# A change to a kernel

A Trainium2 kernel in raw Bass. Each change is traced through the code before it is run; then its result is given, and at the end why.

## The inputs

From the reference program:

~~~python
kernel_name = 'mk_conv_preact_d4_conv_nchw256_r2_aa28fd'
~~~

The reference program's inputs, by name, type and shape:

~~~text
x: float32 [2, 128, 48, 48]
L0_conv_W_cat: float32 [45, 128, 3, 3]
L0_conv_W_scale: float32 [128, 768, 1, 1]
L0_conv_gamma: float32 [128]
L0_conv_beta: float32 [128]
L1_conv_codebook: float32 [8192, 128]
L2_conv_Wk: float32 [1152, 128]
L2_conv_bk: float32 [1152]
L3_conv_off1_w: float32 [18, 128, 3, 3]
L3_conv_off1_b: float32 [18]
L3_conv_dw1: float32 [128, 128, 3, 3]
L3_conv_gn1_s: float32 [128]
L3_conv_gn1_b: float32 [128]
L3_conv_off2_w: float32 [18, 128, 3, 3]
L3_conv_off2_b: float32 [18]
L3_conv_dw2: float32 [128, 128, 3, 3]
L3_conv_gn2_s: float32 [128]
L3_conv_gn2_b: float32 [128]
~~~

## The kernel

This version passes the check below. Parts that the changes do not touch are left out, as marked.

~~~python
from contextlib import ExitStack
import numpy as np
import concourse.bass as bass
from concourse import mybir
P = 128
B, H, W = 2, 48, 48
HW = H * W
N = B * HW
WP = W + 2
HP = H + 2
PADDED = HP * WP
EPS = 1e-5
ROWS = 8
CH = ROWS * W
NCH = H // ROWS
TPC = CH // P
# ... lines 17 to 24 left out
GROUPS = 8
PER = CODES // P // GROUPS
PX = 512
ROW = P + 1
NPX = N // PX
# ... lines 30 to 36 left out
def bc(ap, n):
    return ap.unsqueeze(len(ap.shape)).to_broadcast([*ap.shape, n])
# ... lines 39 to 42 left out
class Tools:
    def __init__(self, nc):
        self.nc, self.n = nc, 0
    def sb(self, ctx, name, shape, dt=F32):
        self.n += 1
        return ctx.enter_context(self.nc.sbuf_tensor(f"{name}_{self.n}", shape, dt))
    def ps(self, ctx, name, shape, dt=F32):
        self.n += 1
        return ctx.enter_context(self.nc.psum_tensor(f"{name}_{self.n}", shape, dt))
    def sem(self, ctx, name):
        self.n += 1
        return ctx.enter_context(self.nc.semaphore(f"{name}_{self.n}"))
# ... lines 55 to 57 left out
    def wait_ge(self, sem, value):
        self.eng.wait_ge(sem, value)
        self.eng.sem_inc(self.spare, 1)
class Chain:
    def __init__(self, eng, sem):
        self.eng, self.sem, self.n = eng, sem, 0
# ... lines 64 to 67 left out
class ImageNorm:
    PS = 2
# ... lines 70 to 88 left out
    def dve_moments(self, dve, src, wait=lambda q: None):
        for q in range(NCH):
            wait(q)
            last = dve.bn_stats(self.stats[:, q, :], src[:, q * CH:(q + 1) * CH])
# ... lines 93 to 97 left out
    def pe(self, pe, use, gmat, ps):
        pe.wait_ge(self.moments_ready, use + 1)
        pe.matmul(ps, gmat, self.mv[:], start=True, stop=True).then_inc(self.group_ready, 1)
# ... lines 101 to 104 left out
    def dve_group(self, dve, use, ps):
# ... lines 106 to 108 left out
        self.chained(dve, dve.tensor_copy(gg[:], ps))
# ... lines 110 to 112 left out
    def dve_scale(self, dve, use, gn=None):
# ... lines 114 to 127 left out
    def dve_affine(self, dve, use, ps, gn=None):
        self.dve_group(dve, use, ps)
        self.dve_scale(dve, use, gn)
class Depthwise:
    PS = ImageNorm.PS + TAPS
    def __init__(self, tools, ctx, a, x, xpad, gm32):
# ... lines 134 to 138 left out
        self.norm = ImageNorm(tools, ctx)
# ... lines 140 to 147 left out
    def pe_norm(self, pe, b, ps):
        self.norm.pe(pe, b, self.gm32, ps[:, 0:2])
    def pe_kernels(self, pe, b, ps):
        pe.wait_ge(self.loaded, 32)
        pe.wait_ge(self.pooled_ready, b + 1)
        for k in range(TAPS):
            mm = pe.matmul(ps[:, 2 + k:3 + k], self.wk[:, k, :], self.pooled[:], start=True, stop=True)
# ... lines 155 to 160 left out
    def dve_norm(self, dve, b, ps):
        self.norm.dve_group(dve, b, ps[:, 0:2])
# ... lines 163 to 169 left out
    def dve_kernels(self, dve, b, ps):
        dve.wait_ge(self.kern_ready, b + 1)
        self.norm.chained(dve, dve.tensor_tensor(self.kern[:], ps[:, 2:2 + TAPS], self.bk[:], ALU.add))
# ... lines 173 to 191 left out
class Opening:
# ... lines 193 to 222 left out
    def half(self, b, h):
        to = self.xpad[:, b * PADDED:(b + 1) * PADDED].rearrange("p (r w) -> p r w", w=WP)
        rows = slice(h * H // 2, (h + 1) * H // 2)
        return (to[:, 1 + rows.start:1 + rows.stop, 1:W + 1],
                self.x[:, b, rows.start * W:rows.stop * W].rearrange("p (r w) -> p r w", w=W))
    def dve(self, dve, ps):
        chain = Chain(dve, self.step)
        var, tmp, scale = self.var[:], self.tmp[:], self.scale[:]
        for b in range(B):
            dve.wait_ge(self.x_in[b], 16)
            for q in range(NCH):
                last = dve.bn_stats(self.stats[:, b, q, :], self.x[:, b, q * CH:(q + 1) * CH])
# ... lines 235 to 242 left out
        chain(dve.tensor_copy(self.gg.rearrange("p b m -> p (b m)"), ps))
# ... lines 244 to 259 left out
    def pe(self, pe, ps):
        pe.wait_ge(self.gm_in, 16)
        pe.wait_ge(self.moments_ready, 1)
        pe.matmul(ps, self.gm32, self.moments.rearrange("p b m -> p (b m)"), start=True, stop=True)\
# ... lines 264 to 276 left out
def guidance(nc, tools, xpad, w_guide, ident, ident_b, a_sel, b_sel, wta, wtb, opening, beside):
    SLOTS, M = 2, B * TPC
    with ExitStack() as ctx:
        gps = [tools.ps(ctx, "g_ps", [P, 512])[:, 0:CH] for _ in range(SLOTS)]
        gtp = [tools.ps(ctx, "gt_ps", [P, 512])[:, 0:CH] for _ in range(SLOTS)]
        wap = [tools.ps(ctx, "wa_ps", [P, 1024], BF16)[0:3 * NA, 0:B * CH] for _ in range(SLOTS)]
        wbp = [tools.ps(ctx, "wb_ps", [P, 1024], BF16)[0:3 * TAPS, 0:B * CH] for _ in range(SLOTS)]
        gsb = tools.sb(ctx, "g_sb", [P, SLOTS, CH])
# ... lines 285 to 299 left out
        STEPS = 7
# ... lines 301 to 310 left out
        def _(pe):
            def conv(r, s):
# ... lines 313 to 315 left out
                for t in range(TAPS):
                    for b in range(B):
                        at = b * PADDED + r * (ROWS * WP) + (t // 3) * WP + t % 3
                        win = xpad[:, bass.ds(at, ROWS * WP)].rearrange("p (r w) -> p r w", w=WP)[:, :, 0:W]
                        mm = pe.matmul(gps[s][b * NGP:(b + 1) * NGP, :], w_guide[:, t, :], win,
# ... lines 321 to 328 left out
            def turn_back(r, s):
                pe.wait_ge(split_done, 1 + r + 1)
                pe.wait_ge(saved, r + 1)
                for b in range(B):
                    for t in range(TPC):
                        w = w3[:, s, B * t + b].rearrange("p k n -> p (k n)")
                        at = slice(b * CH + t * P, b * CH + (t + 1) * P)
# ... lines 336 to 352 left out
        def _(act):
            def save(r, s):
                act.wait_ge(conv_done, r + 1)
                act.wait_ge(turned, r + 1)
                act.copy(gsb[:, s, :], gps[s]).then_inc(g_saved, 1)
# ... lines 358 to 360 left out
            def keep(r, s):
                act.wait_ge(back, SLOTS + r + 1)
                for to, ps in ((wta, wap[s]), (wtb, wbp[s])):
                    cp = act.copy(to.rearrange("p (b n) -> p b n", b=B)[:, :, r * CH:(r + 1) * CH],
                                  ps.rearrange("p (b n) -> p b n", b=B))
# ... lines 366 to 380 left out
        def _(dve):
# ... lines 382 to 384 left out
            for sel, identities in (a_sel, b_sel):
                dve.tensor_copy(sel[:], bc(identities[:], P)).then_inc(cast, 1)
# ... lines 387 to 389 left out
            for r in range(NCH):
# ... lines 391 to 398 left out
                dve.tensor_tensor(e[:, s].rearrange("p (m n) k -> p m n k", m=M), g,
                                  bc(mx.rearrange("p (m n) -> p m n", m=M), TAPS), ALU.subtract).then_inc(shifted, 1)
# ... lines 401 to 404 left out
                chained(4, dve.tensor_tensor(res.rearrange("p m (n k) -> p (m n) k", k=TAPS), e[:, s],
                                             bc(den[:], TAPS), ALU.mult))
                dve.wait_ge(back, r + 1)
                high, mid, low = (w3[:, s, :, :, n] for n in range(3))
# ... lines 409 to 411 left out
                dve.tensor_tensor(low, res[:], mid, ALU.subtract).then_inc(split_done, 1)
# ... lines 413 to 452 left out
def branches(nc, tools, x, xpad, wta, wtb, sel_a, sel_b, w_scale, y, stats, xy, between, beside):
# ... lines 454 to 467 left out
    with ExitStack() as ctx:
        spread = [tools.ps(ctx, "spread", [P, 2, 512]) for _ in range(SPREADS)]
        yps = tools.ps(ctx, "y_ps", [P, 2, 512])
        buf = {way: [tools.sb(ctx, f"prod_{way}", [P, 2 * ROWS * W]) for _ in range(slots)]
               for way, slots in (("acc", ACCS), ("pool", POOLS), ("pe", DIRECTS))}
        xy_each = tools.sb(ctx, "xy_each", [P, 2 * CH])
# ... lines 474 to 487 left out
        def _(pe):
# ... lines 489 to 491 left out
            with pe.Fori(0, B) as b:
# ... lines 493 to 503 left out
                def start_chunk(q):
                    pe.wait_ge(y_free, b * CHUNKS + q + 1)
                    for j in range(2):
                        v = xpad[:, bass.ds(b * PADDED + ((2 * q + j) * ROWS + 1) * WP, ROWS * WP)]
                        pe.matmul(yps[:, j, 0:CH].rearrange("p (r w) -> p r w", w=W), w_scale[:, 0, :],
                                  v.rearrange("p (r w) -> p r w", w=WP)[:, :, 1:W + 1], start=True, stop=False,
                                  skip_group_check=True)
                def add_op(n, last):
# ... lines 512 to 518 left out
                    for h, hr, rows, row, bank in pieces(o):
                        src = product(n)[:, (h * o["half"] + hr) * cols:(h * o["half"] + hr + rows) * cols]
                        dst = yps[:, bank, 0:CH].rearrange("p (r w) -> p r w", w=W)[
# ... lines 522 to 541 left out
        def _(dve):
            def chunk_moments(b, q, j):
                if j < 2:
                    at = b * NCH + 2 * q + j
                    dve.bn_stats(stats.rearrange("p q s -> p (q s)")[:, bass.ds(at * 6, 6)], y[:, bass.ds(at * CH, CH)])
                else:
                    at = b * HW + 2 * q * CH
                    dve.scalar_tensor_tensor(xy_each[:], y[:, bass.ds(at, 2 * CH)], 1.0, x_flat[:, bass.ds(at, 2 * CH)],
# ... lines 550 to 596 left out
        def _(act):
            def save(m):
                act.wait_ge(y_ready, m + 1)
                to = y[:, m * 2 * CH:(m + 1) * 2 * CH].rearrange("p (h n) -> p h n", h=2)
                act.copy(to, yps[:, :, 0:CH]).then_inc(y_free, 1)
# ... lines 602 to 631 left out
def last_moments(dve, x_flat, y, stats, xy, each, b):
    for q in range(NCH - 2, NCH):
        dve.bn_stats(stats[:, b * NCH + q, :], y[:, b * HW + q * CH:b * HW + (q + 1) * CH])
    v = slice(b * HW + (NCH - 2) * CH, (b + 1) * HW)
    at = b * (NCH // 2) + NCH // 2 - 1
    return dve.scalar_tensor_tensor(each, y[:, v], 1.0, x_flat[:, v], ALU.mult, ALU.mult, accum_out=xy[:, at:at + 1])
class Between:
    FIRST = 512
    def __init__(self, tools, ctx, x, y, stats, xy, moments, gb, gm32):
# ... lines 641 to 656 left out
        self.low = tools.sem(ctx, "first_low")
# ... lines 658 to 661 left out
        chain = Chain(dve, self.step)
# ... lines 663 to 667 left out
    def dve(self, dve, ps, each, z, zh, zl):
        chain = Chain(dve, self.step)
        chain.n = self.EARLY_STEPS
# ... lines 671 to 701 left out
        first = self.x[:, 0:self.FIRST]
        chain(dve.scalar_tensor_tensor(first, self.y[:, 0:self.FIRST], s, first, ALU.mult, ALU.add))
        gmean, gsquare = self.gg[:, :, 0], self.gg[:, :, 1]
        dve.wait_ge(self.group_ready, 1)
        chain(dve.tensor_copy(self.gg.rearrange("p b m -> p (b m)"), ps))
# ... lines 707 to 718 left out
        chain(dve.tensor_scalar(z, first, scale[:, 0:1], self.first_shift[:, 0:1], ALU.mult, ALU.add))
        dve.wait_ge(self.high, 1)
        dve.tensor_tensor(zl, z, zh, ALU.subtract).then_inc(self.low, 1)
        chain(dve.scalar_tensor_tensor(self.shift[:], gmean, -1.0, scale, ALU.mult, ALU.mult))
        dve.sem_inc(self.shifts, 1)
    def pe(self, pe, ps):
        pe.wait_ge(self.moments_ready, 1)
        pe.matmul(ps, self.gm32, self.mom.rearrange("p b m -> p (b m)"), start=True, stop=True)\
            .then_inc(self.group_ready, 1)
        pe.wait_ge(self.high, 1)
        pe.wait_ge(self.low, 1)
# ... lines 730 to 737 left out
    def pool(self, pool, early, places):
# ... lines 739 to 743 left out
        v = slice(self.FIRST, N)
# ... lines 745 to 761 left out
class CodeSplit:
    SLOTS = 2
    def __init__(self, nc, tools, ctx, a, ch, cl):
# ... lines 765 to 768 left out
        self.low = tools.sem(ctx, "low_ready")
    def sp(self, sp):
        for g in range(GROUPS):
            s = g % self.SLOTS
            if g >= self.SLOTS:
                sp.wait_ge(self.low, g - self.SLOTS + 1)
            sp.dma_start(self.ct[:, s, :], self.a["codes_t"][:, g, :]).then_inc(self.ct_in[s], 16)
    def pool(self, pool):
        for g in range(GROUPS):
# ... lines 778 to 781 left out
            pool.tensor_tensor(self.cl[g], self.ct[:, s, :], self.ch[g], ALU.subtract).then_inc(self.low, 1)
class CodeRows:
    SLOTS = 2
    def __init__(self, nc, tools, ctx, a, nc2, code_rows):
# ... lines 786 to 792 left out
        self.halved = tools.sem(ctx, "halved")
# ... lines 794 to 819 left out
    def act_all(self, act):
        act.mul(self.nc2, self.c2[:], -0.5).then_inc(self.halved, 1)
        act.wait_ge(self.halved, 1)
TABLE_PAD = W + 1
CORNERS = 4
JOBS = 2 * B
ITILES = TILES // B
OFF_COLS, OFF_PARTS = 32, 4
EARLY = -(-HW // PX)
# ... lines 829 to 834 left out
def code_views(region):
    high, low = [], []
    for g in range(GROUPS):
        pair, n = region[:, g // 2 * 2 * PER * P:(g // 2 + 1) * 2 * PER * P], PER * P // 2
        high.append(pair[:, g % 2 * n:(g % 2 + 1) * n].bitcast(BF16))
        low.append(pair[:, (2 + g % 2) * n:(3 + g % 2) * n].bitcast(BF16))
    return high, low
def finale(nc, tools, a, code_rows, x, xpad, ident, gm32, gm8, nc2, depthwise, between, places, out):
    PXT, STEPS = PX // P, GROUPS // 2
# ... lines 844 to 851 left out
    QUAD = CORNERS * P
    M = ITILES * TAPS
    APART = 2
    BY_SCALAR = 2, 3, 4
    LEAD_STORES = 2
    HALVES = [slice(h * HW // 2, (h + 1) * HW // 2) for h in range(2)]
# ... lines 858 to 860 left out
    zh_late, zl_late = (r.bitcast(BF16) for r in carve(region_code[:, CODES:], [PX * (NPX - EARLY) // 2] * 2))
    z_early, zh_early, zl_early = carve(region_early, [PX * EARLY, PX * EARLY // 2, PX * EARLY // 2])
    zh_early, zl_early = zh_early.bitcast(BF16), zl_early.bitcast(BF16)
    x_flat = x.rearrange("p b n -> p (b n)")
    def chunk_of(early, late, n):
        return early[:, n * PX:(n + 1) * PX] if n < EARLY else late[:, (n - EARLY) * PX:(n - EARLY + 1) * PX]
    def z_places(a, c):
        if c <= EARLY * PX:
            return [v[:, a:c] for v in (z_early, zh_early, zl_early)]
        return [v[:, a - EARLY * PX:c - EARLY * PX] for v in (z_late, zh_late, zl_late)]
    with ExitStack() as ctx:
        y0 = tools.sb(ctx, "y_first", [P, HW])
        m0, m1, runs = carve(region_max, [PXT * GROUPS * P] * 2 + [4 * PX])
        maxima = [m.rearrange("p (u g) -> p u g", u=PXT) for m in (m0, m1)]
        r = carve(runs, [PX] * 4)
        run = [r[0:2], r[2:4]]
        z_late, zt, zq, delta, c0, c1 = carve(region_late, [PX * (NPX - EARLY), PXT * ROW, PX, PX, PER * ROW, PER * ROW])
        zt, zq = (v.rearrange("p (u c) -> p u c", u=PXT) for v in (zt, zq))
        cand = [c0, c1]
        best = tools.sb(ctx, "best", [P, PXT, 8])
        block_id = tools.sb(ctx, "block_id", [P, PXT, 8], U32)
        block_code = tools.sb(ctx, "block_code", [P, PXT], U32)
        fine = tools.sb(ctx, "fine", [P, PXT, PER])
        fine_best = tools.sb(ctx, "fine_best", [P, PXT, 8])
        fine_id = tools.sb(ctx, "fine_id", [P, PXT, 8], U32)
        code = tools.sb(ctx, "code", [P, PXT], U32)
        pos, low, entry, side, wt0, wt1, ix0, ix1, base, wo0, wo1, off_sum, bo0, bo1, gn0, gn1, osb, xt = carve(
            region_lead, [2 * M, 2 * M, M, 4 * M, CORNERS * M, CORNERS * M, M, M, 2 * M,
                          TAPS * OFF_COLS, TAPS * OFF_COLS, 2 * TAPS, 1, 1, 2, 2, CH, NCH * CH])
# ... lines 890 to 894 left out
        xc = tools.sb(ctx, "x_chunk", [P, CH])
# ... lines 896 to 900 left out
        quads = [r[:, at:at + gathered].rearrange("p (k q) -> p k q", k=TAPS) for r, at in (
            (region_early, 0), (region_code, 0), (region_code, gathered), (region_max, 0), (region_late, 0))]
        SLOTS = len(quads)
        early_quads = (xt[:, 0:4 * QUAD], region_early[:, gathered:gathered + QUAD], y1_quads)
        def cand_of(n, u):
            return last_cand[u] if n == NPX else cand[u % 2]
        def cand_sem(n, u):
            if n < NPX:
                return cand_in[u % 2], 16 * (2 * (n - 1) + u // 2 + 1)
            return cand_in[u], 16 * (2 * (NPX - 1) + 1 if u < 2 else 1)
        def slot(T):
            return T if T < 2 else (T - 1) % SLOTS
        def quad(T, k):
            if T != APART:
                return quads[slot(T)][:, k, :]
            at = 0 if k < 4 else 4 if k == 4 else 5
            return early_quads[(k > 3) + (k > 4)][:, (k - at) * QUAD:(k - at + 1) * QUAD]
        def landed(T):
            return early_in if T == APART else quads_in[slot(T)]
        def by_dve(T):
            return T - sum(t < T for t in BY_SCALAR)
        def quads_of(T):
            return 16 * TAPS * (1 if T < 3 else (T - 1) // SLOTS + 1)
        tap0, t2 = carve(runs, [TAPS * P, 3 * P])
        turned_x = [t0, t1, t2]
        w_tap = [v.rearrange("p (t o) -> p t o", t=TAPS) for v in (tap0, tap1)]
        y = [y0[:], y1]
        table = [nc.dram_tensor(f"corners{j}", [TABLE_PAD + HW, CORNERS, P], F32).ap() for j in range(JOBS)]
        norm_ = ImageNorm(tools, ctx)
# ... lines 930 to 945 stand in the diff
        dve_took = tools.sem(ctx, "dve_took")
        turned = tools.sem(ctx, "runs_turned")
        kept = tools.sem(ctx, "maxima_kept")
        zt_turned = tools.sem(ctx, "zt_turned")
        zt_ready = tools.sem(ctx, "zt_ready")
        ones_ready = tools.sem(ctx, "ones_ready")
        block_coded = tools.sem(ctx, "block_coded")
        coded = tools.sem(ctx, "coded")
        max_done = tools.sem(ctx, "max_done")
        found = tools.sem(ctx, "found")
        cand_in = [tools.sem(ctx, "cand_in") for _ in range(4)]
        multiplied = tools.sem(ctx, "multiplied")
        summed = tools.sem(ctx, "summed")
        sel_step = tools.sem(ctx, "sel_step")
        zq_in = tools.sem(ctx, "zq_in")
        zq_turned = tools.sem(ctx, "zq_turned")
        delta_ready = tools.sem(ctx, "delta_ready")
        x_added = tools.sem(ctx, "x_added")
        zeroed = tools.sem(ctx, "zeroed")
        chunk_ready = tools.sem(ctx, "chunk_ready")
        x_turned = tools.sem(ctx, "x_turned")
        x_saved = tools.sem(ctx, "x_saved")
        ends_stored = tools.sem(ctx, "table_ends_stored")
        stored = tools.sem(ctx, "table_stored")
        conv_done = tools.sem(ctx, "off_conv_done")
        off_saved = tools.sem(ctx, "off_saved")
        off_turned = tools.sem(ctx, "off_turned")
        pos_ready = tools.sem(ctx, "pos_ready")
        corner_step = tools.sem(ctx, "corner_step")
        index_ready = tools.sem(ctx, "index_ready")
        quads_in = [tools.sem(ctx, "quads_in") for _ in range(SLOTS)]
# ... lines 977 to 982 stand in the diff
        mixed = tools.sem(ctx, "mixed")
        y_saved = tools.sem(ctx, "y_saved")
        relued = tools.sem(ctx, "relued")
        added = tools.sem(ctx, "added")
        out_stored = tools.sem(ctx, "out_stored")
        dve_spare = tools.sem(ctx, "dve_spare")
        pool_spare = tools.sem(ctx, "pool_spare")
        loads = [(base, a["base"][:, 0:ITILES].rearrange("p t k -> p (t k)")), (off_sum, a["off_sum"])] + [
            (to[s], a[f"{name}{s + 1}"]) for s in range(2)
            for to, name in ((w_off, "w_off"), (b_off, "b_off"), (gn, "gn"))]
        loaded = tools.sem(ctx, "weights_loaded")
        tap_in = [tools.sem(ctx, "tap_in") for _ in range(2)]
        block = ctx.enter_context(nc.Block())
        def search_steps(step):
            for n in range(NPX):
                for s in range(STEPS):
                    step(n, s)
        def jobs(norm, prepare, tile, finish=lambda j: None, late=False):
            def double(k, r, c):
                nxt = k + 1 < JOBS
                if nxt and not late:
                    prepare(k + 1, c, "turn")
                tile(k, r, 0)
                if nxt and not late:
                    prepare(k + 1, c + 1, "x")
# ... lines 1008 to 1015 left out
            for k in range(1, JOBS):
                nxt = k + 1 < JOBS
# ... lines 1018 to 1047 left out
            norm(JOBS + 1)
# ... lines 1049 to 1052 left out
        def stored_by(j):
            return 16 * CORNERS * (1 + LEAD_STORES + NCH * j)
# ... lines 1055 to 1060 left out
        def _(pe):
            def turn(S, h):
                pe.wait_ge(dve_took, BY_DVE * (S + 1) - 1 + h)
                pe.wait_ge(kept, 2 * S + h)
                for u in range(PXT):
                    mm = pe.transpose(turn_ps[:, u, :], run[S % 2][h][:, u * P:(u + 1) * P], ident)
                mm.then_inc(turned, 1)
            def turn_z(n):
                pe.wait_ge(delta_ready, n)
                z = chunk_of(z_early, z_late, n - 1)
                for u in range(PXT):
                    mm = pe.transpose(z_ps[:, u, :], z[:, u * P:(u + 1) * P], ident)
                mm.then_inc(zt_turned, 1)
            def turn_zq(n):
                pe.wait_ge(zq_in, 16 * PXT * n)
                for u in range(PXT):
                    mm = pe.transpose(z_ps[:, u, :], zq[:, u, :], ident)
# ... lines 1078 to 1081 left out
                for t in range(TPC):
                    at = (TPC * c + t) * P
                    mm = pe.transpose(xtp[:, t, :], y0[:, at:at + P], ident)
                mm.then_inc(x_turned, 1)
            def offset_conv(j, r, to):
                for t in range(TAPS):
                    g = t % OFF_PARTS
                    mm = pe.matmul(to[g * OFF_COLS:(g + 1) * OFF_COLS, :], w_off[j // B][:, t, :], window(j % B, r, t),
                                   start=t < OFF_PARTS, stop=t + OFF_PARTS >= TAPS)
                mm.then_inc(conv_done, 1)
            def lead_conv(r):
                pe.wait_ge(loaded, 16 * len(loads))
                pe.wait_ge(relued, 2)
                pe.wait_ge(x_saved, 1 + NCH)
                pe.wait_ge(off_saved, 1 + r)
                pe.wait_ge(pos_ready, 1 + r)
                offset_conv(0, r, off_lead)
            def prepare(j, r, part):
                C = chunk_no(j, r)
                if part == "x":
                    pe.wait_ge(chunk_ready, C + 1)
                    pe.wait_ge(x_saved, C + 1)
                    pe.wait_ge(pos_ready, C + 1)
                    for t in range(TPC):
                        mm = pe.transpose(xtp[:, t, :], xc[:, t * P:(t + 1) * P], ident)
                    mm.then_inc(x_turned, 1)
                elif part == "conv":
                    pe.wait_ge(off_saved, C + 1)
                    offset_conv(j, r, off_ps)
                else:
                    pe.wait_ge(off_saved, C + 2)
                    pe.wait_ge(pos_ready, C + 1)
                    for t in range(TPC):
                        mm = pe.matmul(otp[:, t, 0:2 * TAPS], osb[:, t * P:(t + 1) * P], off_sum,
                                       start=True, stop=True)
                    mm.then_inc(off_turned, 1)
            def lead(n, s, k):
                at = n - L0, s, k
                if at == (0, 0, 13):
                    depthwise.pe_norm(pe, 0, lead_ps)
                if at == (0, 1, 6):
                    depthwise.pe_kernels(pe, 0, lead_ps)
                if at == (1, 0, 3):
                    norm_.pe(pe, 0, gm32, lead_ps[:, 0:ImageNorm.PS])
                for c, when in enumerate(((1, 0, 12), (1, 1, 1), (1, 1, 3), (1, 1, 5), (1, 1, 7), (1, 1, 12))):
                    if at == when:
                        turn_x(c)
                for r, conv_at, turn_at in ((0, (1, 1, 15), (1, 2, 4)), (1, (2, 0, 3), (2, 0, 14))):
                    if at == conv_at:
                        lead_conv(r)
                    if at == turn_at:
                        prepare(0, r, "turn")
            def step(n, s):
                S = n * STEPS + s
                if S == STEPS:
                    pe.wait_ge(between.rest, between.DONE)
                for k in range(NPR):
                    last = LAST[k]
                    if last >= BY_ACT:
                        pe.wait_ge(dve_took, BY_DVE * S + last - BY_ACT + 1)
                    elif last >= 0:
                        pe.wait_ge(act_took, BY_ACT * S + last + 1)
                    elif S:
                        pe.wait_ge(dve_took, BY_DVE * S + last + 1)
                    g, w = 2 * s + k % 2, slice(k // 2 * P, (k // 2 + 1) * P)
                    o = score[SLOT[k]]
                    high, low_ = chunk_of(zh_early, zh_late, n), chunk_of(zl_early, zl_late, n)
                    pe.matmul(o, ch[g][:, w], high, start=True, stop=False)
                    pe.matmul(o, ch[g][:, w], low_, start=False, stop=False)
                    pe.matmul(o, cl[g][:, w], high, start=False, stop=True).then_inc(score_ready, 1)
                    if k in TURN_AT and S:
                        turn(S - 1, TURN_AT.index(k))
                    if k == Z_TURN_AT and n and s == 0:
                        turn_z(n)
                    lead(n, s, k)
                if n and s == STEPS - 1:
                    turn_zq(n)
            def norm(m):
# ... lines 1160 to 1176 stand in the diff
                for g in range(3):
                    pe.wait_ge(turn_saved, 3 + 3 * T + g + 1)
                    for k in range(3):
                        mm = pe.matmul(yps, w_tap[j // B][:, 3 * g + k, :], turned_x[g][:, k * P:(k + 1) * P],
                                       start=g + k == 0, stop=g + k == 4)
                    mm.then_inc(mixed, 1)
            def first_job():
                for h in range(2):
                    turn(NPX * STEPS - 1, h)
                turn_z(NPX)
                pe.wait_ge(dve_took, BY_DVE * NPX * STEPS)
                pe.wait_ge(kept, 2 * NPX * STEPS)
                for q in range(2, NCH):
                    prepare(0, q, "conv")
                    prepare(0, q, "turn")
                tile(0, 0, 0)
                turn_zq(NPX)
                tile(0, 0, 1)
                pe.wait_ge(delta_ready, 1 + NPX)
                depthwise.pe_norm(pe, 1, dps)
                depthwise.pe_kernels(pe, 1, dps)
                for T in range(2, 5):
                    tile(0, T // TPC, T % TPC)
                norm(1)
                tile(0, 5 // TPC, 5 % TPC)
# ... lines 1202 to 1205 left out
                    prepare(1, q, "turn")
                    if q + 1 < NCH:
                        prepare(1, q + 1, "x")
                        prepare(1, q + 1, "conv")
                for t in range(6 + NCH, ITILES):
                    tile(0, t // TPC, t % TPC)
            pe.sem_inc(zq_turned, 1)
            pe.sem_inc(x_turned, 1)
            pe.sem_inc(off_turned, 1)
            pe.sem_inc(turn_done, 3 * TPC)
            pe.sem_inc(mixed, 3)
            between.pe(pe, gps[:, 0:2 * B])
            search_steps(step)
            first_job()
            jobs(norm, prepare, tile)
        @block.scalar
        def _(act):
            def sum_products(n, u):
                act.wait_ge(multiplied, PXT * (n - 1) + u + 1)
                for j in range(PER):
                    v = cand_of(n, u)[:, j * ROW:(j + 1) * ROW]
                    act.activation(v, v, ACT.Identity, accum_out=fine[:, u, j:j + 1]).then_inc(summed, 1)
            def keep(S, h):
                n, s = S // STEPS, S % STEPS
                if s == 0 and n:
# ... lines 1231 to 1240 stand in the diff
                    if to is None:
                        to_h = v
                    else:
                        v = v.rearrange("p (r w) -> p r w", w=W)
                        to_h = to[:, h * H // 2:(h + 1) * H // 2, :]
                    act.activation(to_h, v, func, bias=norm_.shift[:], scale=norm_.scale[:]).then_inc(relued, 1)
            def save_offsets(j, r, ps):
                C = chunk_no(j, r)
                act.wait_ge(conv_done, C + 1)
                act.wait_ge(off_turned, C + 1)
                act.activation(osb, ps, ACT.Identity, bias=b_off[j // B]).then_inc(off_saved, 1)
            def save_x(c):
                act.wait_ge(x_turned, c + 2)
                act.copy(xt[:, c * CH:(c + 1) * CH], lead_ps[:, 0:CH]).then_inc(x_saved, 1)
            def lead(n, s, late):
                at = n - L0, s, late
                if at == (0, 1, False):
                    depthwise.norm.act(act, 0)
                    act.activation(inner(0), x[:, 0, :].rearrange("p (r w) -> p r w", w=W), ACT.Identity,
                                   bias=depthwise.norm.shift[:], scale=depthwise.norm.scale[:])\
                        .then_inc(depthwise.applied, 1)
                if at == (0, 1, True):
                    act.wait_ge(ends_stored, 16 * 2 * JOBS)
                if at == (1, 0, False):
                    norm_.act(act, 0)
# ... lines 1266 to 1276 left out
                if at == (1, 2, False):
                    save_offsets(0, 0, off_lead)
                if at == (2, 0, True):
                    save_offsets(0, 1, off_lead)
            def step(n, s):
# ... lines 1282 to 1286 left out
                for k in range(BY_ACT):
                    m = (2 * s + k) * PER
                    act.wait_ge(score_ready, NPR * S + k + 1)
                    act.activation(run[s % 2][k], score[SLOT[k]], ACT.Identity, bias=nc2[:, m:m + 1])\
# ... lines 1291 to 1293 left out
                lead(n, s, False)
                if S:
                    for h in range(2):
                        keep(S - 1, h)
                if n and s == 0:
                    keep_z(n)
                if n and s in (1, 2):
                    sum_products(n, 2 * (s - 1))
                lead(n, s, True)
            def norm(m):
                b = m % B
                norm_.act(act, m)
                if m < B:
                    normalize(m, x[:, b, :], inner(b), ACT.Identity)
                else:
                    normalize(m, y[b], inner(b) if m < JOBS else None, ACT.Relu)
            def prepare(j, r, part):
                C = chunk_no(j, r)
                if part == "x":
                    at = j % B * PADDED + (r * ROWS + 1) * WP + 1
                    v = xpad[:, at:at + ROWS * WP].rearrange("p (r w) -> p r w", w=WP)[:, :, 0:W]
                    act.wait_ge(x_turned, C + 1)
                    act.wait_ge(relued, 2 * (j + 1))
                    act.copy(xc.rearrange("p (r w) -> p r w", w=W), v).then_inc(chunk_ready, 1)
                    act.wait_ge(x_turned, C + 2)
                    act.wait_ge(stored, stored_by(j - 1))
                    act.copy(xt[:, r * CH:(r + 1) * CH], xtp.rearrange("p t c -> p (t c)")).then_inc(x_saved, 1)
                elif part == "conv":
                    save_offsets(j, r, off_ps)
            def product(T, g):
                act.wait_ge(landed(T), quads_of(T))
                for k in range(3 * g, 3 * g + 3):
                    for c in range(CORNERS):
                        v, at = quad(T, k)[:, c * P:(c + 1) * P], (T * TAPS + k) * CORNERS + c
                        act.activation(v, v, ACT.Identity, scale=weights[0][:, at:at + 1]).then_inc(act_weighted, 1)
            def tile(j, r, u):
                T = tile_no(j, r, u)
                for g in range(3):
                    act.wait_ge(turn_done, 3 * TPC + 3 * T + g + 1)
                    act.wait_ge(mixed, 3 * T + g + 1)
                    act.copy(turned_x[g], tps[g]).then_inc(turn_saved, 1)
                    if T + 1 in BY_SCALAR[1:]:
                        product(T + 1, g)
                act.wait_ge(mixed, 3 + 3 * T + 3)
                act.copy(y[j % B][:, (TPC * r + u) * P:(TPC * r + u + 1) * P], yps).then_inc(y_saved, 1)
            def first_job():
                for h in range(2):
                    keep(NPX * STEPS - 1, h)
                keep_z(NPX)
                for q in range(2, NCH - 1):
                    prepare(0, q, "conv")
                sum_products(NPX, 0)
                prepare(0, NCH - 1, "conv")
                for u in range(1, PXT):
                    sum_products(NPX, u)
                tile(0, 0, 0)
                act.wait_ge(wps_ready, 1)
                for g in range(3):
                    product(BY_SCALAR[0], g)
# ... lines 1353 to 1369 left out
            act.sem_inc(stored, 16 * CORNERS)
            act.sem_inc(turn_saved, 3)
            act.sem_inc(y_saved, 1)
            between.act(act, zh_early[:, 0:PX])
# ... lines 1374 to 1377 left out
        def _(dve):
            apart = Apart(dve, dve_spare)
            chain = Chain(dve, corner_step)
            def find(n, u):
                if u == 0:
                    apart.wait_ge(kept, 2 * STEPS * n)
                dve.max(best[:, u, :], maxima[(n - 1) % 2][:, u, :]).then_inc(max_done, 1)
            def place_block(n, u):
                apart.wait_ge(max_done, PXT * (n - 1) + u + 1)
                dve.max_index(block_id[:, u, :], best[:, u, :], maxima[(n - 1) % 2][:, u, :]).then_inc(found, 1)
            def fine_find(n, u):
                apart.wait_ge(summed, PER * (PXT * (n - 1) + u + 1))
                dve.max(fine_best[:, u, :], fine[:, u, :]).then_inc(sel_step, 1)
            def fine_place(n, u):
                apart.wait_ge(sel_step, 2 * (PXT * (n - 1) + u) + 1)
# ... lines 1393 to 1396 left out
            def name_code(n, u):
                dve.wait_ge(sel_step, 2 * (PXT * (n - 1) + u + 1))
                dve.scalar_tensor_tensor(code[:, u:u + 1], block_id[:, u, 0:1], float(PER), fine_id[:, u, 0:1],
                                         ALU.mult, ALU.add).then_inc(coded, 1)
            def subtract_z(n):
                dve.wait_ge(zq_turned, 1 + n)
                dve.wait_ge(x_added, 1 + 2 * (n - 1))
                dve.tensor_tensor(delta, z_ps.rearrange("p u c -> p (u c)"), chunk_of(z_early, z_late, n - 1),
                                  ALU.subtract).then_inc(delta_ready, 1)
            def prepare(j, r, part):
                if part == "turn":
                    C = chunk_no(j, r)
                    dve.wait_ge(off_turned, 1 + C + 1)
                    at = slice(r * (TPC * 2 * TAPS), (r + 1) * (TPC * 2 * TAPS))
# ... lines 1411 to 1413 left out
            def place(j, r, rows):
                dve.wait_ge(pos_ready, 1 + chunk_no(j, r + rows))
                n = TPC * TAPS
                v, m = slice(2 * n * r, 2 * n * (r + rows)), slice(n * r, n * (r + rows))
                chain(dve.tensor_scalar(low[:, v], pos[:, v], -0.5, 0.0, ALU.add, ALU.max))
                chain(dve.tensor_scalar(low[:, v], low[:, v], float(H - 2), ROUND, ALU.min, ALU.add))
                chain(dve.tensor_scalar(low[:, v], low[:, v], -ROUND, None, ALU.add))
                lo = low[:, v].rearrange("p (m a) -> p m a", a=2)
# ... lines 1422 to 1424 left out
            def weigh(j, r, rows):
                n = TPC * TAPS
                v = slice(2 * n * r, 2 * n * (r + rows))
                p, sd = pos[:, v], side[:, v, :]
                chain(dve.tensor_tensor(p, p, low[:, v], ALU.subtract))
                dve.tensor_scalar(sd[:, :, 0], p, -1.0, 1.0, ALU.mult, ALU.add).then_inc(corner_step, 1)
                dve.tensor_scalar(sd[:, :, 1], p, -1.0, 2.0, ALU.mult, ALU.add).then_inc(corner_step, 1)
                dve.wait_ge(corner_step, chain.n + 1)
                dve.scalar_tensor_tensor(sd[:, :, 0], p, 1.0, sd[:, :, 0], ALU.add, ALU.min)\
                    .then_inc(corner_step, 1)
                dve.wait_ge(corner_step, chain.n + 2)
# ... lines 1436 to 1439 left out
                w = weights[j % B][:, n * CORNERS * r:n * CORNERS * (r + rows)]
# ... lines 1441 to 1448 left out
            def multiply(n, u):
                dve.wait_ge(*cand_sem(n, u))
                if u == 0:
                    dve.wait_ge(zt_ready, n)
                v = cand_of(n, u).rearrange("p (j c) -> p j c", c=ROW)
                zb = zt[:, u, :].unsqueeze(1).to_broadcast([P, PER, ROW])
                dve.tensor_tensor(v, v, zb, ALU.mult).then_inc(multiplied, 1)
            def add(n):
                at = slice((n - 1) * PX, n * PX)
                dve.wait_ge(delta_ready, 1 + n)
                dve.tensor_tensor(delta, delta, chunk_of(z_early, z_late, n - 1), ALU.add).then_inc(x_added, 1)
                dve.wait_ge(x_added, 1 + 2 * (n - 1) + 1)
                dve.tensor_tensor(x_flat[:, at], x_flat[:, at], delta, ALU.add).then_inc(x_added, 1)
                dve.wait_ge(x_added, 1 + 2 * n)
# ... lines 1463 to 1465 left out
            def lead(n, s, k):
# ... lines 1467 to 1470 left out
                if at == (0, 0, 15):
                    depthwise.norm.dve_group(dve, 0, lead_ps[:, 0:ImageNorm.PS])
                if at == (0, 1, 3):
                    depthwise.dve_pool(dve, 0)
                if at == (0, 1, 11):
                    depthwise.dve_kernels(dve, 0, lead_ps)
# ... lines 1477 to 1483 left out
                if at == (1, 0, 4):
                    norm_.dve_group(dve, 0, lead_ps[:, 0:ImageNorm.PS])
# ... lines 1486 to 1505 left out
            def step(n, s):
# ... lines 1507 to 1509 left out
                for k in range(BY_ACT, NPR):
# ... lines 1511 to 1514 left out
                    else:
                        dve.wait_ge(dve_took, BY_DVE * S + k - BY_ACT - 1)
                    r = run[s % 2][k % 2]
                    dve.scalar_tensor_tensor(r, score[SLOT[k]], nc2[:, m:m + 1], r,
                                             ALU.add, ALU.max).then_inc(dve_took, 1)
                    if n and (s, k) in parts:
                        part, u = parts[s, k]
                        part(n, u)
                    lead(n, s, k)
                if n and s == STEPS - 1:
                    subtract_z(n)
            def norm(m):
                b, j = m % B, m - B
                if j < 0:
                    dve.wait_ge(depthwise.done[b], 2 * TAPS)
                    norm_.dve_moments(dve, x[:, b, :])
                else:
                    norm_.dve_moments(dve, y[b],
                                      lambda q: dve.wait_ge(y_saved, 1 + ITILES * j + TPC * (q + 1)))
                norm_.dve_affine(dve, m, nps, gn[j // B] if j >= 0 else None)
                if j >= B:
                    for h in range(2):
                        v = HALVES[h]
                        dve.wait_ge(relued, 2 * m + h + 1)
                        dve.tensor_tensor(x[:, b, v], x[:, b, v], y[b][:, v], ALU.add).then_inc(added, 1)
            def tile(j, r, u):
# ... lines 1541 to 1553 stand in the diff
                    find(NPX, u)
                    place_block(NPX, u)
                    if u:
                        prepare(0, 1 + u, "turn")
                    else:
                        add(NPX - 1)
                for u in range(PXT):
                    multiply(NPX, u)
                prepare(0, NCH - 1, "turn")
                tile(0, 0, 0)
                for u in range(PXT):
                    choose(NPX, u)
                for u in range(PXT):
                    name_code(NPX, u)
                place(0, 2, 4)
                tile(0, 0, 1)
                subtract_z(NPX)
                add(NPX)
                depthwise.norm.dve_moments(dve, x[:, 1, :])
                depthwise.dve_norm(dve, 1, dps)
                depthwise.dve_kernels(dve, 1, dps)
                for t in range(2 * TAPS):
                    if t == TAPS:
                        weigh(0, 2, 4)
                    depthwise.half_tap(dve, 1, t // TAPS, t % TAPS, tap_sums)
                norm(1)
# ... lines 1580 to 1592 left out
            between.dve(dve, gps[:, 0:2 * B], y0[:, 0:2 * CH], z_early[:, 0:PX], zh_early[:, 0:PX], zl_early[:, 0:PX])
# ... lines 1594 to 1597 left out
        def _(pool):
            apart = Apart(pool, pool_spare)
            def gather(n, u):
                c = n - 1
                apart.wait_ge(found, 1 + PXT * c + u + 1)
                if n == NPX:
                    if u < 2:
                        apart.wait_ge(coded, PXT * c)
                elif u >= 2:
                    apart.wait_ge(summed, PER * (PXT * c + u - 1))
                else:
                    apart.wait_ge(coded, PXT * c)
# ... lines 1610 to 1615 left out
            def multiply(n, u):
                pool.wait_ge(*cand_sem(n, u))
                if u == 0:
                    pool.wait_ge(zt_ready, n)
                v = cand[u % 2].rearrange("p (j c) -> p j c", c=ROW)
                zb = zt[:, u, :].unsqueeze(1).to_broadcast([P, PER, ROW])
                pool.tensor_tensor(v, v, zb, ALU.mult).then_inc(multiplied, 1)
            def fetch(n, u):
                c = n - 1
                if n < NPX:
                    pool.wait_ge(sel_step, 2 * (PXT * c + u + 1))
                    pool.wait_ge(block_coded, PXT * c + u + 1)
                    pool.tensor_tensor(code[:, u:u + 1], block_code[:, u:u + 1], fine_id[:, u, 0:1], ALU.add)\
                        .then_inc(coded, 1)
                apart.wait_ge(coded, PXT * c + u + 1)
# ... lines 1631 to 1634 left out
            def add(n):
                at = slice((n - 1) * PX, n * PX)
                pool.wait_ge(delta_ready, 1 + n)
                pool.tensor_tensor(delta, delta, chunk_of(z_early, z_late, n - 1), ALU.add).then_inc(x_added, 1)
                pool.wait_ge(x_added, 1 + 2 * (n - 1) + 1)
                pool.tensor_tensor(x_flat[:, at], x_flat[:, at], delta, ALU.add).then_inc(x_added, 1)
            def step(n, s):
# ... lines 1642 to 1663 left out
                if s == STEPS - 1:
# ... lines 1665 to 1675 left out
                    if n == NPX - 2:
                        apart.wait_ge(stored, stored_by(0))
                        apart.wait_ge(ends_stored, 16 * 2 * JOBS)
# ... lines 1679 to 1690 left out
            def first_job():
# ... lines 1692 to 1700 left out
                for u in range(PXT):
# ... lines 1702 to 1708 left out
            pool.memset(zt[:, :, P:ROW], 1.0).then_inc(ones_ready, 1)
            pool.wait_ge(ones_ready, 1)
            between.pool(pool, EARLY * PX, z_places)
# ... lines 1712 to 1714 left out
            for j in range(1, JOBS):
# ... lines 1716 to 1719 left out
        def _(sp):
# ... lines 1721 to 1724 left out
            for j in range(JOBS):
# ... lines 1726 to 1728 left out
            sp.wait_ge(ends_stored, 16 * 2 * JOBS)
            def store(j, r, rows):
                flat = table[j].rearrange("n s c -> n (s c)")
                for s in range(CORNERS):
                    at = TABLE_PAD + r * CH - (s // 2 * W + s % 2)
                    to = flat[at:at + rows * CH, s * P:(s + 1) * P].rearrange("(t p) c -> p t c", p=P)
                    v = xt[:, r * CH:(r + rows) * CH]
# ... lines 1736 to 1742 left out
            sp.wait_ge(summed, PER * PXT * NPX)
            sp.dma_start(w_tap[1], a["w_tap2"]).then_inc(tap_in[1], 16)
            for j in range(1, JOBS):
# ... lines 1746 to 1752 left out
            sp.wait_ge(stored, stored_by(JOBS - 1))
            sp.wait_ge(out_stored, 16 * 2 * B)
def program(nc, a, out):
    tools = Tools(nc)
    with ExitStack() as ctx:
# ... lines 1758 to 1762 left out
        depthwise = Depthwise(tools, ctx, a, x, xpad, gm32)
# ... lines 1764 to 1767 left out
        xy = tools.sb(ctx, "xy_sums", [P, N // CH // 2])
        moments = tools.sb(ctx, "in_moments", [P, B, 2])
        stats = tools.sb(ctx, "y_stats", [P, N // CH, 6])
# ... lines 1771 to 1823 left out
~~~

## The check

Each version is built for the chip and then run in the instruction-level simulator with its race detector on. The run must end, and the outputs must be finite and agree with the reference within bounds. A version can fail by a data race, a semaphore race, a deadlock, NaN or inf, wrong values, a read of memory that it has not written, or a refusal by the build. The simulator fills memory that was never written with NaN and refuses most reads of bytes that still belong to an earlier tile.

## Change 1, to the kernel above

~~~diff
--- before.py
+++ after.py
@@ -930,16 +930,19 @@
         sums_ps = tools.ps(ctx, "lead_score", [P, 3 * PX])
         score = [sums_ps[:, PX:2 * PX], sums_ps[:, 2 * PX:3 * PX]] + [
             tools.ps(ctx, "score", [P, PX])[:] for _ in range(max(SLOT) - 1)]
-        turn_ps = tools.ps(ctx, "turn_ps", [P, PXT, P])
-        z_ps = tools.ps(ctx, "z_ps", [P, PXT, P])
+        halves_ps = tools.ps(ctx, "halves_ps", [P, 2 * PX])
+        turn_ps = halves_ps[:, 0:PX].rearrange("p (u c) -> p u c", u=PXT)
+        z_ps = halves_ps[:, PX:2 * PX].rearrange("p (u c) -> p u c", u=PXT)
+        upper_ps = halves_ps[:, 0:3 * 2 * P].rearrange("p (k j c) -> p k j c", k=3, c=P)
         lead_ps = sums_ps[:, 0:PX]
         otp = xtp = lead_ps[:, 0:CH].rearrange("p (t n) -> p t n", t=TPC)
         off_lead, off_ps = lead_ps[:, 0:CH], score[0][:, 0:CH]
         tap_sums = sums_ps[:, 0:HW // 2]
         wps = score[1][:, PX - TPC * TAPS * CORNERS:PX]
+        HALVED = max(BY_SCALAR) + 1
         tps = [s[:, 0:3 * P] for s in score[2:5]]
-        yps = turn_ps[:, 0, :]
-        gps = z_ps.rearrange("p u c -> p (u c)")[:, 0:ImageNorm.PS + Depthwise.PS]
+        yps = score[1][:, P:2 * P]
+        gps = score[1][:, 2 * P:2 * P + ImageNorm.PS + Depthwise.PS]
         nps, dps = gps[:, 0:ImageNorm.PS], gps[:, ImageNorm.PS:]
         score_ready = tools.sem(ctx, "score_ready")
         act_took = tools.sem(ctx, "act_took")
@@ -977,6 +980,7 @@
         early_in = tools.sem(ctx, "early_quads_in")
         act_weighted = tools.sem(ctx, "weighted_by_scalar")
         weighted = tools.sem(ctx, "weighted")
+        halved = tools.sem(ctx, "corners_halved")
         wps_ready = tools.sem(ctx, "weights_in_psum")
         turn_done = tools.sem(ctx, "turn_done")
         turn_saved = tools.sem(ctx, "turn_saved")
@@ -1160,17 +1164,20 @@
                 norm_.pe(pe, m, gm32 if m < B else gm8, nps)
             def tile(j, r, u):
                 T = tile_no(j, r, u)
-                if T not in BY_SCALAR:
+                if T < HALVED and T not in BY_SCALAR:
                     pe.wait_ge(weighted, by_dve(T) + 1)
                 for g in range(3):
+                    if T >= HALVED:
+                        pe.wait_ge(halved, 3 * (T - HALVED) + g + 1)
                     if T in BY_SCALAR:
                         pe.wait_ge(act_weighted, 12 * (3 * BY_SCALAR.index(T) + g + 1))
                     pe.wait_ge(turn_saved, 3 * T + g + 1)
+                    low = CORNERS // 2 if T >= HALVED else 0
                     for k in range(3):
-                        for c in range(CORNERS):
+                        for c in range(low, CORNERS):
                             mm = pe.matmul(tps[g][:, k * P:(k + 1) * P],
                                            quad(T, 3 * g + k)[:, c * P:(c + 1) * P], ident,
-                                           start=c == 0, stop=c == CORNERS - 1, is_transpose=True)
+                                           start=c == low, stop=c == CORNERS - 1, is_transpose=True)
                     mm.then_inc(turn_done, 1)
                 pe.wait_ge(y_saved, T + 1)
                 pe.wait_ge(tap_in[j // B], 16)
@@ -1231,10 +1238,10 @@
                     act.wait_ge(found, 1 + PXT * (n - 1))
                 act.wait_ge(turned, 2 * S + h + 1)
                 g = 2 * s + h
-                act.copy(maxima[n % 2][:, :, g * P:(g + 1) * P], turn_ps[:]).then_inc(kept, 1)
+                act.copy(maxima[n % 2][:, :, g * P:(g + 1) * P], turn_ps).then_inc(kept, 1)
             def keep_z(n):
                 act.wait_ge(zt_turned, n)
-                act.copy(zt[:, :, 0:P], z_ps[:]).then_inc(zt_ready, 1)
+                act.copy(zt[:, :, 0:P], z_ps).then_inc(zt_ready, 1)
             def normalize(m, src, to, func):
                 for h in range(2):
                     v = src[:, HALVES[h]]
@@ -1541,13 +1548,34 @@
                 T = tile_no(j, r, u)
                 n = TAPS * CORNERS
                 if u == min(v for v in range(TPC) if tile_no(j, r, v) not in BY_SCALAR):
-                    if T:
+                    if T > HALVED:
+                        dve.wait_ge(halved, 3 * (T - HALVED))
+                    elif T:
                         dve.wait_ge(weighted, by_dve(T))
                     dve.tensor_copy(wps, weights[j % B][:, r * (TPC * n):(r + 1) * (TPC * n)]).then_inc(wps_ready, 1)
                 dve.wait_ge(landed(T), quads_of(T))
                 dve.wait_ge(wps_ready, chunk_no(j, r) + 1)
-                q4 = quads[slot(T)].rearrange("p k (j c) -> p (k j) c", c=P)
-                dve.tensor_tensor(q4, bc(wps[:, u * n:(u + 1) * n], P), q4, ALU.mult).then_inc(weighted, 1)
+                if T < HALVED:
+                    q4 = quads[slot(T)].rearrange("p k (j c) -> p (k j) c", c=P)
+                    dve.tensor_tensor(q4, bc(wps[:, u * n:(u + 1) * n], P), q4, ALU.mult).then_inc(weighted, 1)
+                    return
+                w = wps[:, u * n:(u + 1) * n].rearrange("p (k j) -> p k j", j=CORNERS)
+                q = quads[slot(T)].rearrange("p k (j c) -> p k j c", c=P)
+                def upper(g):
+                    k = slice(3 * g, 3 * g + 3)
+                    return dve.tensor_tensor(upper_ps, bc(w[:, k, 0:2], P), q[:, k, 0:2], ALU.mult)
+                def add(g):
+                    k = slice(3 * g, 3 * g + 3)
+                    dve.tensor_tensor(q[:, k, 2:4], upper_ps, q[:, k, 2:4], ALU.add).then_inc(halved, 1)
+                first = upper(0)
+                first.then_inc(corner_step, 1)
+                chain.n += 1
+                chain(dve.tensor_tensor(q[:, :, 2:4], bc(w[:, :, 2:4], P), q[:, :, 2:4], ALU.mult))
+                add(0)
+                for g in range(1, 3):
+                    dve.wait_ge(halved, 3 * (T - HALVED) + g)
+                    chain(upper(g))
+                    add(g)
             def first_job():
                 dve.wait_ge(dve_took, BY_DVE * NPX * STEPS)
                 for u in range(PXT):
~~~

### Trace

1. The diff, in order.
- `turn_ps` and `z_ps` become views of a new two-bank `halves_ps`. `upper_ps` is its first 768 fp32 columns.
- `yps` moves to `score[1][:, 128:256]` and `gps` to `score[1][:, 256:269]`. `HALVED` is 5.
- A semaphore `halved` is added.
- PE `tile`: for T >= 5 it waits on `halved` per group and transposes only corners 2 and 3.
- ACT: two copies drop `[:]`.
- DVE `tile`: for T >= 5 it forms upper products in `upper_ps`, scales the lower corners in place and adds, three groups per tile.

2. Space and operands. Two banks replace two one-bank tensors, so the total does not grow. `upper_ps` is [P,3,2,128], 3072 bytes, covering bank 0 of the pair and half of bank 1. Each new DVE instruction has at most one PSUM input: `bc(w...)` with `q` in SBUF, or `upper_ps` with `q`. The outputs to PSUM are fp32, a 4-byte dtype, as the PSUM page of the Trainium skill requires. `turn_ps` and `z_ps` are already access patterns, so dropping `[:]` is sound.

3. Arithmetic. For group 0, `upper(0)` writes w0*q0 and w1*q1. The chained instruction scales `q[:, :, 2:4]` for all nine taps, and `add(0)` adds the two. PE then accumulates corners 2 and 3 with `start=c == low`, low = 2. The sum over four corners is preserved.

4. `halved` counts. At T=5 the adds raise it to 1, 2, 3; PE waits for 1, 2, 3. At T=6 PE waits for 4, 5, 6. With 72 tiles in all, the last T=71 gives 3*66+3 = 201 on both sides. `weighted` now stops at 2 (T=0 and T=1); the printed waits for it have T < 5, and T=5 itself waits for `by_dve(5)` = 2. These close. Lines that might wait on `weighted` elsewhere are left out.

5. Order inside the DVE tile. `first.then_inc(corner_step, 1)` with `chain.n += 1`, then a chained instruction, makes both completions count before `add(0)`. `upper(1)` is preceded by `dve.wait_ge(halved, 3 * (T - HALVED) + g)` with g=1, so `add(0)` has finished reading `upper_ps`. The same holds for g=2.

6. Does anything hold `upper(0)` of the next tile behind `add(2)` of the last? T=6 has u=0 and waits `halved` >= 3, which covers T=5. T=7 has u=1: it skips that branch and waits only on `landed(7)` and `wps_ready` >= 3. The first is a DMA count, the second was met at T=6. `add(2)` of T=6 brings `halved` to 6, and no printed line in tile 7 waits for 6 before `upper(0)` overwrites `upper_ps`. So the write after read from tile 6 to tile 7 rests on queue order alone. The Vector page warns only about read-after-write without a semaphore, so this is a possible fault rather than a certain one; the loop itself waits for exactly this hazard at g=1 and 2.

7. Old contents of the shared columns. `between.pe` now writes `score[1][:, 256:260]` before the search. Could the first search matmul overwrite it before DVE reads? `between.pe` also waits on `self.low`, which DVE raises after `tensor_copy(self.gg..., ps)` through its chain. That closes it. `turn_ps` and `z_ps` are last used in `first_job`, and DVE reaches T=5 after `find(NPX, u)` and after `subtract_z(NPX)`, whose result `add` waits for.

8. What lives in bank `score[1]` now? `tap_sums = sums_ps[:, 0:1152]` takes its columns 0:128, `yps` 128:256, `gps` 256:269, `wps` 404:512. No bytes overlap. The accumulation group on `yps` opens and ends inside one PE `tile`, and the `gps` matmuls with `start=True` come between tiles, so no group loses its bits.

9. Can two engines be in that bank at once? PE writes `yps` for tile T after `turn_saved` >= 3+3T+g+1, `y_saved` >= T+1 and `tap_in`. None concerns DVE's use of `wps` or `tap_sums`. In `first_job` PE runs `for T in range(2, 5): tile(...)` while DVE runs the 18 `half_tap` calls that take `tap_sums`, after `dve_kernels(dve, 1, dps)`. Tiles 2 to 4 are weighted by ACT, so PE waits for nothing from DVE there except what came before.

10. The same in steady state. While PE mixes tile T into `yps`, DVE may already run tile T+1, whose `upper` and lower products read `wps` in the same bank. DVE's entry waits are `landed` and `wps_ready`, neither tied to PE's mix of T. ACT also reads `yps` at `act.copy(y..., yps)`, waiting only for `mixed`, beside DVE reads of `wps`. Before the change `yps` had the `turn_ps` bank, so PE's mixing and ACT's copy stayed out of the bank that holds `wps`.

11. The rule. The PSUM page of the Trainium skill states that any two of TensorE, VectorE and ScalarE on one bank and quadrant at once raise a collision, disjoint columns included. All these accesses cover all four quadrants. The overlap is unordered over many tiles.

12. Weighing. Counts, shapes, arithmetic and operand legality close. The strongest fault is the bank holding `yps`, `wps` and `tap_sums` with PE, ACT and DVE unordered among them, met first around tiles 0 to 5. The unguarded reuse of `upper_ps` at tiles with u = 1 and 2 comes later and is in the same class. The forecast is a race in PSUM; what could spare it is a detector that judges only overlapping bytes and trusts one engine's order.

Verdict before the run: it fails with a data race (chance of passing: 27 in 100).

### Result

The version failed with a data race.

~~~text
PsumBankConflict: PSUM bank conflict (core 0): PE WRITE(lead_score_179) and the earlier DVE READ(lead_score_179) both use PSUM bank 2, partitions 0-31, and nothing orders them: the earlier instruction is DVE instruction #1122 and engine PE is only synchronized with DVE instructions through #1104.
Prior Instruction I-13927 : DVE TensorTensor wait:S[weights_in_psum_228]>=1 out=[dt.float32@code_region_29_set:[[10240, 128], [1, 4608]]] in=[dt.float32@lead_score_179_set+1464:[[1536, 128], [1, 36], [0, 128]], dt.float32@code_region_29_set:[[10240, 128], [1, 4608]]] op=AluOpType.mult  update:S[weighted_226]++1
Current Instruction I-6712 :  PE Matmult wait:S[turn_saved_230]>=4 out=[dt.float32@lead_score_179_set+1152:[[1536, 128], [1, 128]]] in=[dt.float32@code_region_29_set+9216:[[10240, 128], [1, 128]], dt.float32@max_region_155_set+8192:[[10240, 128], [1, 128]]] start_tensor_calc=True stop_tensor_calc=False tile_size=(128, 128) tile_position=(0, 0) 
~~~

## Why change 1 failed

Another version passed the same check. Against the failing version (the hunks that bear on the fault; 4 others are left out):

~~~diff
--- before.py
+++ after.py
@@ -930,19 +930,19 @@
         sums_ps = tools.ps(ctx, "lead_score", [P, 3 * PX])
         score = [sums_ps[:, PX:2 * PX], sums_ps[:, 2 * PX:3 * PX]] + [
             tools.ps(ctx, "score", [P, PX])[:] for _ in range(max(SLOT) - 1)]
-        halves_ps = tools.ps(ctx, "halves_ps", [P, 2 * PX])
-        turn_ps = halves_ps[:, 0:PX].rearrange("p (u c) -> p u c", u=PXT)
-        z_ps = halves_ps[:, PX:2 * PX].rearrange("p (u c) -> p u c", u=PXT)
-        upper_ps = halves_ps[:, 0:3 * 2 * P].rearrange("p (k j c) -> p k j c", k=3, c=P)
+        turn_ps = tools.ps(ctx, "turn_ps", [P, PXT, P])
+        z_ps = tools.ps(ctx, "z_ps", [P, PXT, P])
         lead_ps = sums_ps[:, 0:PX]
         otp = xtp = lead_ps[:, 0:CH].rearrange("p (t n) -> p t n", t=TPC)
-        off_lead, off_ps = lead_ps[:, 0:CH], score[0][:, 0:CH]
+        off_lead = lead_ps[:, 0:CH]
+        off_ps = [score[0][:, 0:CH]] + [z_ps.rearrange("p u c -> p (u c)")[:, PX - CH:PX]] * (JOBS - 1)
+        HALVED = max(BY_SCALAR) + 1
+        upper_ps = sums_ps[:, PX:PX + 3 * 2 * P].rearrange("p (k j c) -> p k j c", k=3, c=P)
         tap_sums = sums_ps[:, 0:HW // 2]
         wps = score[1][:, PX - TPC * TAPS * CORNERS:PX]
-        HALVED = max(BY_SCALAR) + 1
         tps = [s[:, 0:3 * P] for s in score[2:5]]
-        yps = score[1][:, P:2 * P]
-        gps = score[1][:, 2 * P:2 * P + ImageNorm.PS + Depthwise.PS]
+        yps = turn_ps[:, 0, :]
+        gps = z_ps.rearrange("p u c -> p (u c)")[:, 0:ImageNorm.PS + Depthwise.PS]
         nps, dps = gps[:, 0:ImageNorm.PS], gps[:, ImageNorm.PS:]
         score_ready = tools.sem(ctx, "score_ready")
         act_took = tools.sem(ctx, "act_took")
~~~

The cause is `yps = score[1][:, P:2 * P]`. It puts PE's mixing output in the bank that holds `wps`. `sums_ps` is `[P, 3 * PX]`, so `score[1]` starts at element 1024. Then `yps` starts at 1152, the message's output offset. `wps` starts at 1024 + 404 = 1428, and the u = 1 slice at 1428 + 36 = 1464, the DVE read offset.

PE's wait `turn_saved` >= 4 is `3 + 3 * T + g + 1` with T = 0, g = 0: the first mix of tile 0. The DVE instruction, updating `weighted`, is tile 1's multiply, which waited only on `landed(1)` and `wps_ready` >= 1. PE's tile 0 waits reach DVE instruction #1104; the read is #1122. The columns are disjoint, yet the message's rule counts one bank and partition quadrant.

Hunk 1 cures it: `yps = turn_ps[:, 0, :]` returns mixing to another bank, and `gps` returns to `z_ps`, also out of the `wps` bank. `upper_ps` moves into `sums_ps`; among its accesses and those of `wps` only DVE appears in the printed tile lines.

A run on a chip can go wrong too: the Trainium skill's PSUM page says a TensorE write at the same time as a VectorE read in one bank and quadrant raises `PSUM_COLLISION`, disjoint columns included, and that colliding reads mostly get wrong data.

The trace in hindsight. The forecast was right. Step 10 decided it: PE mixing tile T into `yps` against DVE reading `wps` for tile T+1. The message names the T = 0, T+1 = 1 case, where DVE runs the single whole-tile multiply. Step 9, the `tap_sums` overlap, rests partly on the left-out body of `half_tap` and was not reached by the run. Step 6's reuse of `upper_ps` at u = 1 and 2 is likewise not settled, since the run stopped earlier and the hunk shown moves `upper_ps` without adding a wait there. One half of the doubt in step 12 is settled: between two engines in PSUM the detector judges by bank and partition quadrant, not by overlapping bytes. Whether it trusts one engine's order is not shown.

To carry over. When a PSUM view moves into a bank that other views share, list every engine that touches that bank and check that each pair on different engines is ordered, even where the columns are disjoint.
